# A change to a kernel

A Trainium2 kernel in raw Bass. Each change is traced through the code before it is run; then its result is given, and at the end why.

## The inputs

From the reference program:

~~~python
kernel_name = 'mk_xattn_seq_d2_seqx_r2_369d7a'
~~~

The reference program's inputs, by name, type and shape:

~~~text
x: float32 [32, 256, 512]
ctx_512: float32 [32, 256, 256]
fside_BxSxS_0: float32 [32, 256, 256]
L0_xattn_a_ln1_g: float32 [512]
L0_xattn_a_ln1_b: float32 [512]
L0_xattn_a_ln2_g: float32 [256]
L0_xattn_a_ln2_b: float32 [256]
L0_xattn_a_Wq: float32 [512, 512]
L0_xattn_a_bq: float32 [512]
L0_xattn_a_Wk: float32 [256, 512]
L0_xattn_a_bk: float32 [512]
L0_xattn_a_Wv: float32 [256, 512]
L0_xattn_a_bv: float32 [512]
L0_xattn_a_Wo: float32 [512, 512]
L0_xattn_a_bo: float32 [512]
L0_xattn_v_ln1_g: float32 [512]
L0_xattn_v_ln1_b: float32 [512]
L0_xattn_v_ln2_g: float32 [256]
L0_xattn_v_ln2_b: float32 [256]
L0_xattn_v_Wq: float32 [512, 512]
L0_xattn_v_bq: float32 [512]
L0_xattn_v_Wk: float32 [256, 512]
L0_xattn_v_bk: float32 [512]
L0_xattn_v_Wv: float32 [256, 512]
L0_xattn_v_bv: float32 [512]
L0_xattn_v_Wo: float32 [512, 512]
L0_xattn_v_bo: float32 [512]
L0_xattn_ln_g: float32 [512]
L0_xattn_ln_b: float32 [512]
L0_xattn_fc_W: float32 [512, 512]
L0_xattn_fc_b: float32 [512]
L1_xattn_Wq: float32 [512, 512]
L1_xattn_bq: float32 [512]
L1_xattn_Wk: float32 [256, 512]
L1_xattn_bk: float32 [512]
L1_xattn_Wv: float32 [256, 512]
L1_xattn_bv: float32 [512]
L1_xattn_Wo: float32 [512, 512]
L1_xattn_bo: float32 [512]
~~~

## The kernel

This version passes the check below. Parts that the changes do not touch are left out, as marked.

~~~python
from contextlib import ExitStack
import concourse.bass as bass
from concourse import mybir
F32 = mybir.dt.float32
F32R = mybir.dt.float32r
ALU = mybir.AluOpType
ACT = mybir.ActivationFunctionType
AX = mybir.AxisListType
P = 128
EPS = 1e-5
HI, LO = 0, 1
VECTORS = [(f"{k}_{name}", width) for k in ("a", "v")
           for name, width in (("g1", 512), ("g2", 256), ("bq", 512), ("bk", 512), ("bv", 512))]
VECTORS += [("1_bq", 512), ("1_bk", 512), ("1_bv", 512), ("ln_g", 512), ("ln_b", 512)]
ROWS = [("a_b1", 512), ("a_b2", 256), ("a_g1", 512), ("a_g2", 256), ("v_b1", 512), ("v_b2", 256), ("v_g1", 512),
        ("v_g2", 256), ("a_bo", 512), ("v_bo", 512), ("fc_b", 512), ("1_bo", 512)]
def build_kernel(nc, x, ctx, ctxT, fside, vectors, rows, weights, fc_W, out):
    B, L, D = x.shape
    K, C = ctx.shape[1:]
    E = weights["a"]["Wo"].shape[0]
    NT, NK, ND, NC, NE = L // P, K // P, D // P, C // P, E // P
    SCALE = float(E) ** -0.5
    ATT = ("a", "v", "1")
# ... lines 24 to 29 left out
    with ExitStack() as stack:
        def sb(name, shape, dt=F32, on=stack):
            return on.enter_context(nc.sbuf_tensor("t_" + name, shape, dt))
        def sem(name):
            return stack.enter_context(nc.semaphore(name))
        M = {k: sb(f"M_{k}", [P, 2, ND, C], F32R) for k in ATT}
# ... lines 36 to 40 left out
        bias_attn = sb("bias_attn", [P, D])
        bias_fc = sb("bias_fc", [P, D])
        bias_1 = sb("bias_1", [P, D])
        ident = sb("ident", [P, P])
        banks = [stack.enter_context(nc.psum_tensor(f"bank{j}", [P, 512], F32)) for j in range(8)]
        x_in, x_hat = (sb(n, [P, NT, D]) for n in ("x_in", "x_hat"))
        ctx_in, fside_in, ctx1_in, a_hat, v_hat = (
            sb(n, [P, NK, C]) for n in ("ctx_in", "fside_in", "ctx1_in", "a_hat", "v_hat"))
        ctxT1_in = sb("ctxT1_in", [P, NC, K])
        xT = sb("xT", [P, 2, ND, L], F32R)
        kT = {k: sb(f"kT_{k}", [P, 2, NC, K], F32R) for k in "av"}
        o_hat = sb("o_hat", [P, NT, D])
        shift, top, total, exp_bias, row_sum, inverse = (
            {k: sb(f"{n}_{k}", [P, NT]) for k in "av1"}
            for n in ("shift", "top", "total", "exp_bias", "row_sum", "inverse"))
        NS = 3 * 2
        stats, moments = sb("stats", [P, NS, 6]), sb("moments", [P, NS, 2])
        var, rstd, neg_mean, offset = (sb(n, [P, NS]) for n in ("var", "rstd", "neg_mean", "offset"))
        o_stats, o_moments = sb("o_stats", [P, NT, 6]), sb("o_moments", [P, NT, 2])
        o_var, o_rstd, o_neg_mean, o_offset = (sb(n, [P, NT]) for n in ("o_var", "o_rstd", "o_neg_mean", "o_offset"))
        power = sb("power", [P, NS])
        ones = sb("ones", [P, P])
        cols = sb("cols", [P, n_columns])
        kb, vb, qb = ({k: sb(f"{n}_{k}", [P, NE]) for k in ("a", "v")} for n in ("kb", "vb", "qb"))
        qk = {k: sb(f"qk_{k}", [P, 1]) for k in ATT}
        with ExitStack() as folding:
            row = {n: sb(f"row_{n}", [P, width], on=folding) for n, width in ROWS
                   if n[2:] in ("b1", "b2", "g2") or n == "v_bo"}
            raw = [dict(WqT=sb(f"WqT{j}", [P, NE, D], on=folding), WkT=sb(f"WkT{j}", [P, NE, C], on=folding),
                        WvT=sb(f"WvT{j}", [P, NE, C], on=folding), Wo=sb(f"Wo{j}", [P, NE, D], on=folding))
                   for j in range(2)]
            raw_fc = sb("raw_fc", [P, ND, D], on=folding)
            M_full = sb("M_full", [P, ND, C], on=folding)
            O_full = sb("O_full", [P, NC, D], on=folding)
            terms = sb("terms", [P, NE, 256], on=folding)
            u_part, row_part, row_term = (sb(n, [P, D], on=folding) for n in ("u_part", "row_part", "row_term"))
            m_part, m_term = (sb(n, [P, C], on=folding) for n in ("m_part", "m_term"))
        x_bias, o, y = (sb(n, [P, NT, D]) for n in ("x_bias", "o", "y"))
        oT, yT = (sb(n, [P, 2, ND, L], F32R) for n in ("oT", "yT"))
        kT["1"] = sb("kT_1", [P, 2, NC, K], F32R)
        rows_split, qT, pT, cT = ({k: sb(f"{n}_{k}", [P, 2, 2, 256], F32R) for k in "av1"}
                                  for n in ("rows", "qT", "pT", "cT"))
        probs = {k: sb(f"probs_{k}", [P, NT, K]) for k in "av1"}
        A0, A1, A2, F0, F1, F2, N0, N1 = banks
        names = """
            x_loaded ctx_loaded fside_loaded ctx1_loaded ctxT1_loaded out0_stored out1_stored
            q_a_done q_v_done q_1_done s_a_done s_v_done s_1_done pT_a_done pT_v_done pT_1_done
            c_a_done c_v_done c_1_done xT0_done xT1_done oT0_done oT1_done yT0_done yT1_done
# ... lines 89 to 100 left out
        """.split()
        names += [f"qk_weights_{k}" for k in ATT] + [f"vo_weights_{k}" for k in ATT]
        names += """
            columns_loaded rows_a_loaded rows_v_loaded biases_loaded fc_loaded ident_ready ones_ready
            G_done H_done u_done m_done row_done kb_ready qb_half qb_ready vb_ready qk_ready
            u_step row_added M_scaled M_high M_split O_scaled O_high O_split
            u_copied m_copied row_copied row_step m_step fc_high fc_split
        """.split()
        s = {n: sem(n) for n in names}
        def column(name, j=None):
            at, width = vector_at[name]
            return cols[:, at:at + width] if j is None else cols[:, at + j:at + j + 1]
        def kbias(k):
            return kb[k] if k in kb else column(k + "_bk")
        def qbias(k):
            return qb[k] if k in qb else column(k + "_bq")
        def vbias(k):
            return vb[k] if k in vb else column(k + "_bv")
        G_bank, H_bank, u_bank, small_bank, row_bank = banks[0:2], banks[2:4], banks[4], banks[5], banks[6]
        x_rows = x.rearrange("b (t p) d -> b p t d", p=P)
        ctx_rows = ctx.rearrange("b (t p) d -> b p t d", p=P)
        ctxT_rows = ctxT.rearrange("b (t p) d -> b p t d", p=P)
        fside_rows = fside.rearrange("b (t p) d -> b p t d", p=P)
        out_rows = out.rearrange("b (t p) d -> b p t d", p=P)
        STEPS = 2 * (NE - 1)
        block = stack.enter_context(nc.Block())
        HEAD = [(-1, "N"), (0, "NA"), (1, "NAF")]
        TAIL = [(B - 1, "AFZ"), (B, "FZ"), (B + 1, "Z")]
        def whole_program(engine, fold, iteration):
            fold(0, "a")
            fold(1, "v")
            iteration(*HEAD[0])
            fold(2, "1")
            fold(3, "fc")
            for i, stages in HEAD[1:]:
                iteration(i, stages)
            with engine.Fori(2, B - 1) as i:
                iteration(i, "NAFZ")
            for i, stages in TAIL:
                iteration(i, stages)
        @block.sync
        def _(sp):
            def load_weights(n, k, names, sem_name):
                for name in names:
                    sp.dma_start(raw[n % 2][name][:, :, :],
                                 weights[k][name].rearrange("(c p) n -> p c n", p=P)).then_inc(s[sem_name], 16)
            def spread_row(target, name, sem_name):
                sp.dma_start(target[:, :], rows[name].partition_broadcast(P)).then_inc(s[sem_name], 16)
            def fold(n, k):
                if n == 0:
                    sp.dma_start(cols[:, :], vectors).then_inc(s["columns_loaded"], 16)
                if n < 2:
                    load_weights(n, k, ("WqT", "WkT"), "qk_weights_" + k)
                    for name in ("b2", "b1", "g2"):
                        spread_row(row[f"{k}_{name}"], f"{k}_{name}", f"rows_{k}_loaded")
                    spread_row(u[k], k + "_g1", f"rows_{k}_loaded")
                    load_weights(n, k, ("WvT", "Wo"), "vo_weights_" + k)
                if n == 1:
                    for target, name in ((bias_attn, "a_bo"), (row["v_bo"], "v_bo"), (bias_1, "1_bo"), (bias_fc, "fc_b")):
                        spread_row(target, name, "biases_loaded")
                    sp.dma_start(raw_fc[:, :, :], fc_W.rearrange("(c p) n -> p c n", p=P)).then_inc(s["fc_loaded"], 16)
                if n == 2:
                    sp.wait_ge(s["G_done"], 1)
                    sp.wait_ge(s["u_step"], NE)
                    sp.wait_ge(s["m_step"], STEPS)
                    load_weights(n, k, ("WqT", "WkT"), "qk_weights_1")
                    sp.wait_ge(s["H_done"], 1)
                    sp.wait_ge(s["row_step"], STEPS)
                    load_weights(n, k, ("WvT", "Wo"), "vo_weights_1")
            def iteration(i, stages):
                n, a, f, z = i + 1, i, i - 1, i - 2
                if "F" in stages:
                    sp.wait_ge(s["rows_1_split"], f)
                    sp.dma_start(ctx1_in[:, :, :], ctx_rows[f]).then_inc(s["ctx1_loaded"], 16)
                    sp.wait_ge(s["kT_1_split"], f)
                    sp.dma_start(ctxT1_in[:, :, :], ctxT_rows[f]).then_inc(s["ctxT1_loaded"], 16)
                if "N" in stages:
                    sp.wait_ge(s["a_hat_ready"], n)
                    sp.dma_start(ctx_in[:, :, :], ctx_rows[n]).then_inc(s["ctx_loaded"], 16)
                    sp.wait_ge(s["v_hat_ready"], n)
                    sp.dma_start(fside_in[:, :, :], fside_rows[n]).then_inc(s["fside_loaded"], 16)
                    sp.wait_ge(s["x_bias_ready"], n)
                    sp.dma_start(x_in[:, :, :], x_rows[n]).then_inc(s["x_loaded"], 16)
                if "Z" in stages:
                    sp.wait_ge(s["z0_ready"], z + 1)
                    sp.dma_start(out_rows[z, :, 0], y[:, 0, :]).then_inc(s["out0_stored"], 16)
                    sp.wait_ge(s["z1_ready"], z + 1)
                    sp.dma_start(out_rows[z, :, 1], y[:, 1, :]).then_inc(s["out1_stored"], 16)
# ... lines 189 to 192 left out
        def _(pe):
            def product3(out, left, right, chunks):
                passes = [(h, g) for h, g in ((HI, HI), (HI, LO), (LO, HI))]
                for c in range(chunks):
                    for h, g in passes:
                        mm = pe.matmul(out, left(h, c), right(g, c), start=c == 0 and (h, g) == (HI, HI),
                                       stop=c == chunks - 1 and (h, g) == (LO, HI))
                return mm
            def project(bank, k, source):
                for j in range(NC):
                    mm = product3(bank[:, j * L:(j + 1) * L], lambda h, c: M[k][:, h, c, j * P:(j + 1) * P],
                                  lambda g, c: source[:, g, c, :], ND)
                return mm
            def scores(bank, k):
                for t in range(NT):
                    mm = product3(bank[:, t * K:(t + 1) * K], lambda h, c: qT[k][:, h, c, t * P:(t + 1) * P],
                                  lambda g, c: kT[k][:, g, c, :], NC)
                return mm
            def turn(bank, blocks):
                for j, b in enumerate(blocks):
                    mm = pe.transpose(bank[:, j * P:(j + 1) * P], b, ident[:, :])
                return mm
            def turned_probs(k):
                return [probs[k][:, t, c * P:(c + 1) * P] for c in range(NK) for t in range(NT)]
            def mix(bank, k):
                for j in range(NC):
                    mm = product3(bank[:, j * L:(j + 1) * L], lambda h, c: rows_split[k][:, h, c, j * P:(j + 1) * P],
                                  lambda g, c: pT[k][:, g, c, :], NK)
                return mm
            def turned(tile, half):
                return [tile[:, t, c * P:(c + 1) * P] for c in (2 * half, 2 * half + 1) for t in range(NT)]
            def attention_out(bank, t):
                for k in "av":
                    for c in range(NC):
                        for h, g in ((HI, HI), (HI, LO), (LO, HI)):
                            mm = pe.matmul(bank[:, :], cT[k][:, h, c, t * P:(t + 1) * P], Wvo[k][:, g, c, :],
                                           start=k == "a" and c == 0 and (h, g) == (HI, HI),
                                           stop=k == "v" and c == NC - 1 and (h, g) == (LO, HI))
                return mm
            def iteration(i, stages):
# ... lines 233 to 267 left out
                if "F" in stages:
                    pe.wait_ge(s["oT0_split"], f + 1)
                    pe.wait_ge(s["oT1_split"], f + 1)
                    product3(F2[:, :], lambda h, c: oT[:, h, c, 0:P],
                             lambda g, c: Wfc[:, g, c, :], ND).then_inc(s["fc0_done"], 1)
                    product3(F0[:, :], lambda h, c: oT[:, h, c, P:2 * P],
                             lambda g, c: Wfc[:, g, c, :], ND).then_inc(s["fc1_done"], 1)
                if "A" in stages:
                    pe.wait_ge(s["probs_a"], a + 1)
                    turn(A1, turned_probs("a")).then_inc(s["pT_a_done"], 1)
                    pe.wait_ge(s["probs_v"], a + 1)
                    turn(A2, turned_probs("v")).then_inc(s["pT_v_done"], 1)
                if "N" in stages:
                    pe.wait_ge(s["ident_ready"], 2)
                    pe.wait_ge(s["x_hat_ready"], n + 1)
                    if "Z" in stages:
                        pe.wait_ge(s["z0_ready"], z + 1)
                        pe.wait_ge(s["z1_ready"], z + 1)
                    turn(N0, turned(x_hat, 0)).then_inc(s["xT0_done"], 1)
                    turn(N1, turned(x_hat, 1)).then_inc(s["xT1_done"], 1)
                if "F" in stages:
                    pe.wait_ge(s["y1_ready"], f + 1)
# ... lines 290 to 298 left out
                if "F" in stages:
                    pe.wait_ge(s["yT0_split"], f + 1)
                    pe.wait_ge(s["yT1_split"], f + 1)
                    project(F0, "1", yT).then_inc(s["q_1_done"], 1)
                if "A" in stages:
                    pe.wait_ge(s["c_a_split"], a + 1)
                    pe.wait_ge(s["c_v_split"], a + 1)
                    attention_out(A2, 0).then_inc(s["attn0_done"], 1)
                if "F" in stages:
                    pe.wait_ge(s["q_1_split"], f + 1)
                    pe.wait_ge(s["kT_1_split"], f + 1)
                    scores(F1, "1").then_inc(s["s_1_done"], 1)
                if "A" in stages:
                    attention_out(A1, 1).then_inc(s["attn1_done"], 1)
                if "N" in stages:
                    pe.wait_ge(s["a_hat_ready"], n + 1)
                    pe.wait_ge(s["xT0_split"], n + 1)
                    turn(N0, [a_hat[:, t, c * P:(c + 1) * P] for c in range(NC) for t in range(NK)]).then_inc(s["kT_a_done"], 1)
                    pe.wait_ge(s["v_hat_ready"], n + 1)
                    pe.wait_ge(s["xT1_split"], n + 1)
                    turn(N1, [v_hat[:, t, c * P:(c + 1) * P] for c in range(NC) for t in range(NK)]).then_inc(s["kT_v_done"], 1)
                if "F" in stages:
                    pe.wait_ge(s["probs_1"], f + 1)
                    turn(F2, turned_probs("1")).then_inc(s["pT_1_done"], 1)
            def fold(n, k):
                def whole(out, left, right):
                    for e in range(NE):
                        mm = pe.matmul(out, left(e), right(e), start=e == 0, stop=e == NE - 1)
                    return mm
                if k == "fc":
                    pe.wait_ge(s["row_copied"], 2)
                    pe.wait_ge(s["row_step"], 4 * STEPS)
                    pe.matmul(row_bank[:, :], ones[:, :], row_part[:, :], start=True, stop=True).then_inc(s["row_done"], 1)
                    pe.wait_ge(s["fc_split"], 1)
                    pe.wait_ge(s["M_split"], 3)
                    pe.wait_ge(s["O_split"], 3)
                    pe.wait_ge(s["m_copied"], 3)
                    pe.wait_ge(s["u_copied"], 3)
                    pe.wait_ge(s["row_copied"], 3)
                    return
                w = raw[n % 2]
                pe.wait_ge(s["qk_weights_" + k], 32)
                pe.wait_ge(s["M_split"], n)
                for i in range(ND):
                    mm = whole(G_bank[i // 2][:, (i % 2) * C:(i % 2 + 1) * C],
                               lambda e: w["WqT"][:, e, i * P:(i + 1) * P], lambda e: w["WkT"][:, e, :])
                mm.then_inc(s["G_done"], 1)
                pe.wait_ge(s["vo_weights_" + k], 32)
                pe.wait_ge(s["O_scaled"], n)
                for j in range(NC):
                    mm = whole(H_bank[j][:, :], lambda e: w["WvT"][:, e, j * P:(j + 1) * P], lambda e: w["Wo"][:, e, :])
                mm.then_inc(s["H_done"], 1)
                pe.wait_ge(s["ones_ready"], 1)
                pe.wait_ge(s["u_step"], NE * (n + 1))
                pe.wait_ge(s["u_copied"], n)
                pe.matmul(u_bank[:, :], ones[:, :], u_part[:, :], start=True, stop=True).then_inc(s["u_done"], 1)
                pe.wait_ge(s["m_step"], (n + 1) * STEPS)
                pe.wait_ge(s["qk_ready"], n + 1)
                pe.wait_ge(s["m_copied"], n)
                pe.matmul(small_bank[:, NC:NC + 1], ones[:, :], qk[k][:, :], start=True, stop=True)
                for j in range(NC):
                    mm = pe.matmul(small_bank[:, j:j + 1], m_part[:, j * P:(j + 1) * P], ones[:, 0:1], start=True, stop=True)
                mm.then_inc(s["m_done"], 1)
                pe.wait_ge(s["row_step"], (n + 1) * STEPS)
                if k == "1":
                    pe.wait_ge(s["row_copied"], 1)
                pe.matmul(row_bank[:, :], ones[:, :], row_part[:, :], start=k != "v", stop=k != "a").then_inc(s["row_done"], 1)
            whole_program(pe, fold, iteration)
        def halves(tile, part, half):
            return tile[:, part, 2 * half:2 * half + 2, :].rearrange("p c l -> p (c l)")
        def flat(tile, part):
            return tile[:, part, :, :].rearrange("p c l -> p (c l)")
        @block.scalar
        def _(act):
            def high(target, bank, name, count):
                act.wait_ge(s[name + "_done"], count)
                act.copy(target, bank[:, :]).then_inc(s[name + "_high"], 1)
            def high_q(k, bank, count):
                act.wait_ge(s[f"q_{k}_done"], count)
                act.activation(qT[k][:, HI, 0, :], bank[:, 0:L], ACT.Identity, bias=m[k][:, 0:1])
                act.activation(qT[k][:, HI, 1, :], bank[:, L:2 * L], ACT.Identity,
                               bias=m[k][:, 1:2]).then_inc(s[f"q_{k}_high"], 1)
            def exponentials(k, bank, count):
                act.wait_ge(s["bias_" + k], count)
                for t in range(NT):
                    ins = act.activation(probs[k][:, t, :], bank[:, t * K:(t + 1) * K], ACT.Exp, scale=SCALE,
                                         bias=exp_bias[k][:, t:t + 1], accum_out=row_sum[k][:, t:t + 1])
                ins.then_inc(s["exp_" + k], 1)
            def iteration(i, stages):
                n, a, f, z = i + 1, i, i - 1, i - 2
                if "A" in stages:
                    high_q("a", A0, a + 1)
                if "F" in stages:
                    act.wait_ge(s["o_offset_ready"], f + 1)
                    for t in range(NT):
                        ins = act.activation(o_hat[:, t, :], o[:, t, :], ACT.Identity, bias=o_offset[:, t:t + 1],
                                             scale=o_rstd[:, t:t + 1])
                    ins.then_inc(s["o_hat_ready"], 1)
                if "Z" in stages:
                    high(flat(cT["1"], HI), F0, "c_1", z + 1)
                if "A" in stages:
                    act.wait_ge(s["a_hat_ready"], a + 1)
                    act.wait_ge(s["c_a_done"], a)
                    act.copy(flat(rows_split["a"], HI), a_hat[:, :, :].rearrange("p c l -> p (c l)")).then_inc(s["rows_a_high"], 1)
                    act.wait_ge(s["v_hat_ready"], a + 1)
                    act.wait_ge(s["c_v_done"], a)
                    act.copy(flat(rows_split["v"], HI), v_hat[:, :, :].rearrange("p c l -> p (c l)")).then_inc(s["rows_v_high"], 1)
                    high_q("v", A1, a + 1)
                if "F" in stages:
                    high(halves(oT, HI, 0), F1, "oT0", f + 1)
                    high(halves(oT, HI, 1), F2, "oT1", f + 1)
                    act.wait_ge(s["ctx1_loaded"], 16 * (f + 1))
                    act.wait_ge(s["c_1_done"], f)
                    act.copy(flat(rows_split["1"], HI), ctx1_in[:, :, :].rearrange("p c l -> p (c l)")).then_inc(s["rows_1_high"], 1)
                if "A" in stages:
                    exponentials("a", A2, a + 1)
                    exponentials("v", A0, a + 1)
                if "F" in stages:
                    act.wait_ge(s["ctxT1_loaded"], 16 * (f + 1))
                    act.wait_ge(s["s_1_done"], f)
                    act.copy(flat(kT["1"], HI), ctxT1_in[:, :, :].rearrange("p c l -> p (c l)")).then_inc(s["kT_1_high"], 1)
                if "A" in stages:
                    high(flat(pT["a"], HI), A1, "pT_a", a + 1)
                    high(flat(pT["v"], HI), A2, "pT_v", a + 1)
                if "N" in stages:
                    high(halves(xT, HI, 0), N0, "xT0", n + 1)
                    high(halves(xT, HI, 1), N1, "xT1", n + 1)
                if "F" in stages:
                    high(halves(yT, HI, 0), F1, "yT0", f + 1)
                    high(halves(yT, HI, 1), F2, "yT1", f + 1)
                if "A" in stages:
                    high(flat(cT["a"], HI), A0, "c_a", a + 1)
                    high(flat(cT["v"], HI), A1, "c_v", a + 1)
                if "F" in stages:
                    high_q("1", F0, f + 1)
                    exponentials("1", F1, f + 1)
                if "N" in stages:
                    high(flat(kT["a"], HI), N0, "kT_a", n + 1)
                    high(flat(kT["v"], HI), N1, "kT_v", n + 1)
                if "F" in stages:
                    high(flat(pT["1"], HI), F2, "pT_1", f + 1)
            def fold(n, k):
                if k == "fc":
                    act.wait_ge(s["fc_loaded"], 16)
                    for j in range(ND):
                        ins = act.activation(Wfc[:, HI, j, :], raw_fc[:, j, :], ACT.Identity, scale=column("ln_g", j))
                    ins.then_inc(s["fc_high"], 1)
                    return
                if k == "1":
                    act.wait_ge(s["G_done"], n + 1)
                    for j in range(2):
                        ins = act.copy(halves(M[k], HI, j), G_bank[j][:, :])
                    ins.then_inc(s["M_high"], 1)
                else:
                    act.wait_ge(s["M_scaled"], n + 1)
                    act.copy(flat(M[k], HI), M_full[:, :, :].rearrange("p c l -> p (c l)")).then_inc(s["M_high"], 1)
                act.wait_ge(s["H_done"], n + 1)
                act.wait_ge(s["O_split"], n)
                for j in range(NC):
                    if k == "1":
                        ins = act.copy(O_full[:, j, :], H_bank[j][:, :])
                    else:
                        ins = act.activation(O_full[:, j, :], H_bank[j][:, :], ACT.Identity, scale=column(k + "_g2", j))
                ins.then_inc(s["O_scaled"], 1)
                act.wait_ge(s["O_scaled"], n + 1)
                act.copy(flat(Wvo[k], HI), O_full[:, :, :].rearrange("p c l -> p (c l)")).then_inc(s["O_high"], 1)
            whole_program(act, fold, iteration)
        @block.vector
        def _(dve):
            def low(target, source, high, name, count):
                dve.wait_ge(s[name + "_high"], count)
                dve.tensor_tensor(target, source, high, ALU.subtract).then_inc(s[name + "_split"], 1)
            def low_q(k, bank, count):
                dve.wait_ge(s[f"q_{k}_high"], count)
                for j in range(NC):
                    ins = dve.scalar_tensor_tensor(out=qT[k][:, LO, j, :], in0=bank[:, j * L:(j + 1) * L],
                                                   scalar=m[k][:, j:j + 1], in1=qT[k][:, HI, j, :],
                                                   op0=ALU.add, op1=ALU.subtract)
                ins.then_inc(s[f"q_{k}_split"], 1)
            def softmax_bias(k, bank, count):
                dve.wait_ge(s[f"s_{k}_done"], count)
                dve.tensor_reduce(top[k][:, :], bank[:, :].rearrange("p (t l) -> p t l", t=NT), AX.X,
                                  ALU.max).then_inc(s["top_" + k], 1)
                dve.wait_ge(s["top_" + k], 2 * count - 1)
                dve.scalar_tensor_tensor(out=total[k][:, :], in0=top[k][:, :], scalar=SCALE, in1=shift[k][:, :],
                                         op0=ALU.mult, op1=ALU.add).then_inc(s["top_" + k], 1)
                dve.wait_ge(s["top_" + k], 2 * count)
                dve.tensor_tensor(exp_bias[k][:, :], shift[k][:, :], total[k][:, :],
                                  ALU.subtract).then_inc(s["bias_" + k], 1)
# ... lines 488 to 494 left out
            def add_shift(k, source):
                for t in range(NT):
                    ins = dve.tensor_tensor_reduce(o_hat[:, t, :], source[:, t, :], u[k][:, :], SCALE, u0[k][:, 0:1],
                                                   ALU.mult, ALU.add, shift[k][:, t:t + 1])
                return ins
            def iteration(i, stages):
# ... lines 501 to 522 left out
                if "Z" in stages:
                    dve.wait_ge(s["y_bias_ready"], z + 1)
                    dve.wait_ge(s["z0_done"], z + 1)
                    dve.tensor_tensor(y[:, 0, :], N0[:, :], y[:, 0, :], ALU.add).then_inc(s["z0_ready"], 1)
                if "N" in stages:
                    dve.wait_ge(s["stats_ready"], 1)
# ... lines 529 to 533 left out
                if "N" in stages:
                    dve.wait_ge(s["moments_ready"], n + 1)
                    dve.tensor_scalar(neg_mean[:, :], moments[:, :, 0], -1.0, None, ALU.mult)
                    dve.tensor_scalar(var[:, :], moments[:, :, 1], EPS, None, ALU.add).then_inc(s["var_ready"], 1)
                if "Z" in stages:
                    dve.wait_ge(s["z1_done"], z + 1)
                    dve.tensor_tensor(y[:, 1, :], N1[:, :], y[:, 1, :], ALU.add).then_inc(s["z1_ready"], 1)
                if "A" in stages:
                    softmax_bias("a", A2, a + 1)
# ... lines 543 to 545 left out
                if "F" in stages:
                    dve.wait_ge(s["o_bias_ready"], f + 1)
                    dve.wait_ge(s["fc0_done"], f + 1)
                    dve.wait_ge(s["out0_stored"], 16 * f)
                    dve.tensor_tensor(y[:, 0, :], F2[:, :], o[:, 0, :], ALU.add)
                if "N" in stages:
                    dve.wait_ge(s["x_hat_ready"], n + 1)
                    if "F" in stages:
                        dve.wait_ge(s["shift_1"], f)
                    add_shift("a", x_hat).then_inc(s["shift_a"], 1)
                if "F" in stages:
                    dve.wait_ge(s["fc1_done"], f + 1)
                    dve.wait_ge(s["out1_stored"], 16 * f)
                    dve.tensor_tensor(y[:, 1, :], F0[:, :], o[:, 1, :], ALU.add).then_inc(s["y1_ready"], 1)
                if "A" in stages:
                    low(flat(pT["a"], LO), A1[:, :], flat(pT["a"], HI), "pT_a", a + 1)
                    low(flat(pT["v"], LO), A2[:, :], flat(pT["v"], HI), "pT_v", a + 1)
                if "N" in stages:
                    low(halves(xT, LO, 0), N0[:, :], halves(xT, HI, 0), "xT0", n + 1)
                    low(halves(xT, LO, 1), N1[:, :], halves(xT, HI, 1), "xT1", n + 1)
                if "F" in stages:
                    low(halves(yT, LO, 0), F1[:, :], halves(yT, HI, 0), "yT0", f + 1)
                    low(halves(yT, LO, 1), F2[:, :], halves(yT, HI, 1), "yT1", f + 1)
                if "N" in stages:
                    dve.wait_ge(s["shift_a"], n + 1)
                    add_shift("v", x_hat).then_inc(s["shift_v"], 1)
                if "A" in stages:
# ... lines 573 to 580 left out
                if "A" in stages:
                    dve.wait_ge(s["x_bias_ready"], a + 1)
                    dve.wait_ge(s["attn0_done"], a + 1)
                    dve.tensor_tensor(o[:, 0, :], A2[:, :], x_bias[:, 0, :], ALU.add).then_inc(s["o0_ready"], 1)
                if "F" in stages:
                    dve.wait_ge(s["shift_1"], f + 1)
# ... lines 587 to 592 left out
                if "A" in stages:
                    dve.wait_ge(s["attn1_done"], a + 1)
                    dve.tensor_tensor(o[:, 1, :], A1[:, :], x_bias[:, 1, :], ALU.add).then_inc(s["o1_ready"], 1)
                    dve.wait_ge(s["o1_ready"], a + 1)
                    dve.bn_stats(o_stats[:, 1, :], o[:, 1, :]).then_inc(s["o_stats_ready"], 1)
                    dve.wait_ge(s["o_stats_ready"], 1)
                    dve.wait_ge(s["o_stats_ready"], a + 1)
                    for t in range(NT):
                        ins = dve.bn_aggr(o_moments[:, t, :], o_stats[:, t, :])
                    ins.then_inc(s["o_moments_ready"], 1)
                    dve.wait_ge(s["o_moments_ready"], a + 1)
                    dve.tensor_scalar(o_neg_mean[:, :], o_moments[:, :, 0], -1.0, None, ALU.mult)
                    dve.tensor_scalar(o_var[:, :], o_moments[:, :, 1], EPS, None, ALU.add).then_inc(s["o_var_ready"], 1)
                if "F" in stages:
                    low(flat(pT["1"], LO), F2[:, :], flat(pT["1"], HI), "pT_1", f + 1)
                if "N" in stages:
                    low(flat(kT["a"], LO), N0[:, :], flat(kT["a"], HI), "kT_a", n + 1)
                    low(flat(kT["v"], LO), N1[:, :], flat(kT["v"], HI), "kT_v", n + 1)
            def fold(n, k):
                if k == "fc":
                    dve.wait_ge(s["fc_high"], 1)
                    for j in range(ND):
                        ins = dve.scalar_tensor_tensor(out=Wfc[:, LO, j, :], in0=raw_fc[:, j, :], scalar=column("ln_g", j),
                                                       in1=Wfc[:, HI, j, :], op0=ALU.mult, op1=ALU.subtract)
                    ins.then_inc(s["fc_split"], 1)
                    dve.wait_ge(s["row_done"], 4)
                    dve.tensor_tensor(bias_fc[:, :], row_bank[:, :], bias_fc[:, :], ALU.add).then_inc(s["row_copied"], 1)
                    return
                normed = k in kb
                w = raw[n % 2]
                dve.wait_ge(s["columns_loaded"], 16)
                dve.wait_ge(s["qk_weights_" + k], 32)
                def sums(target, matrix, vector, first, chunks, done):
                    width = vector.shape[-1]
                    for j, e in enumerate(chunks):
                        term = terms[:, j * width // 256:(j + 1) * width // 256, :].rearrange("p a b -> p (a b)")
                        ins = dve.tensor_tensor_reduce(term, matrix[:, e, :], vector[:, :], 1.0, first[:, e:e + 1],
                                                       ALU.mult, ALU.add, target[:, e:e + 1])
                    ins.then_inc(s[done], 1)
                    dve.wait_ge(s[done], n + 1)
                if normed:
                    dve.wait_ge(s[f"rows_{k}_loaded"], 64)
                    sums(kb[k], w["WkT"], row[k + "_b2"], column(k + "_bk"), range(NE), "kb_ready")
                    sums(qb[k], w["WqT"], row[k + "_b1"], column(k + "_bq"), (0, 1), "qb_half")
                    sums(qb[k], w["WqT"], row[k + "_b1"], column(k + "_bq"), (2, 3), "qb_ready")
                    dve.wait_ge(s["vo_weights_" + k], 32)
                    sums(vb[k], w["WvT"], row[k + "_b2"], column(k + "_bv"), range(NE), "vb_ready")
                dve.tensor_tensor_reduce(terms[:, 0, 0:NE], qbias(k)[:, :], kbias(k)[:, :], 1.0, 0.0,
                                         ALU.mult, ALU.add, qk[k][:, :]).then_inc(s["qk_ready"], 1)
                dve.wait_ge(s["qk_ready"], n + 1)
                dve.wait_ge(s["u_done"], n)
                dve.tensor_scalar(u_part[:, :], w["WqT"][:, 0, :], kbias(k)[:, 0:1], None,
                                  ALU.mult).then_inc(s["u_step"], 1)
                for e in range(1, NE):
                    dve.wait_ge(s["u_step"], NE * n + e)
                    ins = dve.scalar_tensor_tensor(out=u_part[:, :], in0=w["WqT"][:, e, :], scalar=kbias(k)[:, e:e + 1],
                                                   in1=u_part[:, :], op0=ALU.mult, op1=ALU.add)
                    ins.then_inc(s["u_step"], 1)
                dve.wait_ge(s["G_done"], n + 1)
                if normed:
# ... lines 653 to 658 left out
                    dve.tensor_tensor(flat(M[k], LO), M_full[:, :, :].rearrange("p c l -> p (c l)"), flat(M[k], HI),
                                      ALU.subtract).then_inc(s["M_split"], 1)
                else:
                    dve.wait_ge(s["M_high"], n + 1)
                    for j in range(2):
                        ins = dve.tensor_tensor(halves(M[k], LO, j), G_bank[j][:, :], halves(M[k], HI, j), ALU.subtract)
                    ins.then_inc(s["M_split"], 1)
                dve.wait_ge(s["M_split"], n + 1)
                dve.wait_ge(s["u_done"], n + 1)
                if normed:
                    dve.tensor_tensor(u[k][:, :], u_bank[:, :], u[k][:, :], ALU.mult).then_inc(s["u_copied"], 1)
                else:
                    dve.tensor_copy(u[k][:, :], u_bank[:, :]).then_inc(s["u_copied"], 1)
                dve.wait_ge(s["m_done"], n + 1)
                if normed:
                    dve.tensor_tensor(m[k][:, :], small_bank[:, 0:NC], column(k + "_g2"), ALU.mult)
                else:
                    dve.tensor_copy(m[k][:, :], small_bank[:, 0:NC])
                dve.tensor_scalar(u0[k][:, :], small_bank[:, NC:NC + 1], SCALE, None, ALU.mult).then_inc(s["m_copied"], 1)
                dve.wait_ge(s["O_high"], n + 1)
                dve.tensor_tensor(flat(Wvo[k], LO), O_full[:, :, :].rearrange("p c l -> p (c l)"), flat(Wvo[k], HI),
                                  ALU.subtract).then_inc(s["O_split"], 1)
                if k != "a":
                    dve.wait_ge(s["biases_loaded"], 64)
                    bias = bias_attn if k == "v" else bias_1
                    if k == "v":
                        dve.tensor_tensor(bias[:, :], bias[:, :], row["v_bo"][:, :], ALU.add).then_inc(s["row_added"], 1)
                        dve.wait_ge(s["row_added"], 1)
                    dve.wait_ge(s["row_done"], n + 1)
                    dve.tensor_tensor(bias[:, :], row_bank[:, :], bias[:, :], ALU.add).then_inc(s["row_copied"], 1)
            whole_program(dve, fold, iteration)
        @block.gpsimd
        def _(pool):
            pool.memset(ones[:, :], 1.0).then_inc(s["ones_ready"], 1)
            pool.memset(ident[:, :], 0.0).then_inc(s["ident_ready"], 1)
            pool.wait_ge(s["ident_ready"], 1)
# ... lines 695 to 698 left out
            def normalise(target, source, scale, shift, t):
                return pool.tensor_scalar(target[:, t, :], source[:, t, :], scale, shift, ALU.mult, ALU.add)
            def low(target, source, high, name, count):
                pool.wait_ge(s[name + "_high"], count)
                pool.tensor_tensor(target, source, high, ALU.subtract).then_inc(s[name + "_split"], 1)
            def iteration(i, stages):
                n, a, f, z = i + 1, i, i - 1, i - 2
                if "F" in stages:
                    pool.wait_ge(s["o_var_ready"], f + 1)
                    pool.tensor_tensor(o_rstd[:, :], o_var[:, :], power[:, 0:NT], ALU.pow).then_inc(s["o_rstd_ready"], 1)
                    pool.wait_ge(s["o_rstd_ready"], f + 1)
                    pool.tensor_tensor(o_offset[:, :], o_neg_mean[:, :], o_rstd[:, :], ALU.mult).then_inc(s["o_offset_ready"], 1)
                if "A" in stages:
                    pool.wait_ge(s["x_loaded"], 16 * (a + 1))
                    pool.wait_ge(s["o1_ready"], a)
                    for t in range(NT):
                        ins = pool.tensor_tensor(x_bias[:, t, :], x_in[:, t, :], bias_attn[:, :], ALU.add)
                    ins.then_inc(s["x_bias_ready"], 1)
                    low(flat(rows_split["a"], LO), a_hat[:, :, :].rearrange("p c l -> p (c l)"), flat(rows_split["a"], HI), "rows_a", a + 1)
                    low(flat(rows_split["v"], LO), v_hat[:, :, :].rearrange("p c l -> p (c l)"), flat(rows_split["v"], HI), "rows_v", a + 1)
                if "F" in stages:
                    pool.wait_ge(s["o_hat_ready"], f + 1)
                    for t in range(NT):
                        ins = pool.tensor_tensor(o[:, t, :], o[:, t, :], bias_fc[:, :], ALU.add)
                    ins.then_inc(s["o_bias_ready"], 1)
                    low(flat(rows_split["1"], LO), ctx1_in[:, :, :].rearrange("p c l -> p (c l)"), flat(rows_split["1"], HI), "rows_1", f + 1)
                if "N" in stages:
                    pool.wait_ge(s["var_ready"], n + 1)
                    pool.tensor_tensor(rstd[:, :], var[:, :], power[:, :], ALU.pow).then_inc(s["rstd_ready"], 1)
                    pool.wait_ge(s["rstd_ready"], n + 1)
                    pool.tensor_tensor(offset[:, :], neg_mean[:, :], rstd[:, :], ALU.mult).then_inc(s["offset_ready"], 1)
                    pool.wait_ge(s["power_set"], 1)
                    pool.wait_ge(s["offset_ready"], n + 1)
                    pool.wait_ge(s["xT1_done"], n)
                    pool.wait_ge(s["shift_v"], n)
                    for t in range(NT):
                        ins = normalise(x_hat, x_in, rstd[:, t:t + 1], offset[:, t:t + 1], t)
                    ins.then_inc(s["x_hat_ready"], 1)
                    pool.wait_ge(s["power_set"], 1)
                    pool.wait_ge(s["rows_a_split"], n)
                    pool.wait_ge(s["kT_a_done"], n)
                    for t in range(NK):
                        ins = normalise(a_hat, ctx_in, rstd[:, NT + t:NT + t + 1], offset[:, NT + t:NT + t + 1], t)
                    ins.then_inc(s["a_hat_ready"], 1)
                    pool.wait_ge(s["power_set"], 1)
                    pool.wait_ge(s["rows_v_split"], n)
                    pool.wait_ge(s["kT_v_done"], n)
                    for t in range(NK):
                        ins = normalise(v_hat, fside_in, rstd[:, NT + NK + t:NT + NK + t + 1],
                                        offset[:, NT + NK + t:NT + NK + t + 1], t)
                    ins.then_inc(s["v_hat_ready"], 1)
                if "F" in stages:
                    low(flat(kT["1"], LO), ctxT1_in[:, :, :].rearrange("p c l -> p (c l)"), flat(kT["1"], HI), "kT_1", f + 1)
                    pool.wait_ge(s["yT1_done"], f + 1)
                    pool.wait_ge(s["shift_1"], f + 1)
                    for t in range(NT):
                        ins = pool.tensor_tensor(y[:, t, :], y[:, t, :], bias_1[:, :], ALU.add)
                    ins.then_inc(s["y_bias_ready"], 1)
            def weighted_sum(part, term, matrix, vector, before, step):
                def times(target, e):
                    column_e = vector[:, e:e + 1].to_broadcast([P, target.shape[-1]])
                    return pool.tensor_tensor(target[:, :], matrix[:, e, :], column_e, ALU.mult)
                times(part, 0)
                for e in range(1, NE):
                    times(term, e).then_inc(s[step], 1)
                    pool.wait_ge(s[step], before + 2 * e - 1)
                    ins = pool.tensor_tensor(part[:, :], part[:, :], term[:, :], ALU.add)
                    ins.then_inc(s[step], 1)
                    pool.wait_ge(s[step], before + 2 * e)
            def fold(n, k):
                w = raw[n % 2]
                if k == "fc":
                    pool.wait_ge(s["fc_loaded"], 16)
                    pool.wait_ge(s["row_done"], 3)
                    weighted_sum(row_part, row_term, raw_fc, column("ln_b"), STEPS * n, "row_step")
                    return
                pool.wait_ge(s["columns_loaded"], 16)
                pool.wait_ge(s["qk_weights_" + k], 32)
                if k in kb:
                    pool.wait_ge(s["qb_ready"], n + 1)
                pool.wait_ge(s["m_done"], n)
                weighted_sum(m_part, m_term, w["WkT"], qbias(k), STEPS * n, "m_step")
                pool.wait_ge(s["vo_weights_" + k], 32)
                if k in kb:
                    pool.wait_ge(s["vb_ready"], n + 1)
                pool.wait_ge(s["row_done"], n)
                weighted_sum(row_part, row_term, w["Wo"], vbias(k), STEPS * n, "row_step")
            whole_program(pool, fold, iteration)
def kernel(**inputs):
    import numpy as np
    import concourse.bacc as bacc
    from concourse.bass_utils import run_bass_kernel_spmd
    nc = bacc.Bacc("TRN2", target_bir_lowering=False, num_devices=1)
    arrays = {}
    def dram(name, a):
        arrays[name] = np.ascontiguousarray(a)
        return nc.dram_tensor(name, arrays[name].shape, mybir.dt.from_np(arrays[name].dtype), kind="ExternalInput").ap()
    prefix = {"a": "L0_xattn_a_", "v": "L0_xattn_v_", "1": "L1_xattn_"}
    source = {"ln1_g": "g1", "ln1_b": "b1", "ln2_g": "g2", "ln2_b": "b2"}
    named = {f"{k}_{source.get(name, name)}": np.asarray(inputs[prefix[k] + name])
             for k in "av1" for name in (*source, "bq", "bk", "bv", "bo") if prefix[k] + name in inputs}
    named |= {name: np.asarray(inputs["L0_xattn_" + name]) for name in ("ln_g", "ln_b", "fc_b")}
    vectors = dram("vectors", np.concatenate([named[n].reshape(-1, P).T for n, _ in VECTORS], axis=1))
    rows = {n: dram("row_" + n, named[n]) for n, _ in ROWS}
    weights = {}
    for k in "av1":
        Wq, Wk, Wv, Wo = (np.asarray(inputs[prefix[k] + n]) for n in ("Wq", "Wk", "Wv", "Wo"))
        own = {"WqT": Wq.T, "WkT": Wk.T, "WvT": Wv.T, "Wo": Wo}
        weights[k] = {n: dram(f"{n}_{k}", w) for n, w in own.items()}
    x = dram("x", inputs["x"])
    ctx = dram("ctx", inputs["ctx_512"])
    ctxT = dram("ctxT", np.asarray(inputs["ctx_512"]).transpose(0, 2, 1))
    fside = dram("fside", inputs["fside_BxSxS_0"])
    fc_W = dram("fc_W", inputs["L0_xattn_fc_W"])
    out = nc.dram_tensor("out", x.shape, F32, kind="ExternalOutput").ap()
    build_kernel(nc, x, ctx, ctxT, fside, vectors, rows, weights, fc_W, out)
    result = run_bass_kernel_spmd(nc, [arrays], core_ids=[0])
    return result.results[0]["out"]
~~~

## The check

Each version is built for the chip and then run in the instruction-level simulator with its race detector on. The run must end, and the outputs must be finite and agree with the reference within bounds. A version can fail by a data race, a semaphore race, a deadlock, NaN or inf, wrong values, a read of memory that it has not written, or a refusal by the build. The simulator fills memory that was never written with NaN and refuses most reads of bytes that still belong to an earlier tile.

## Change 1, to the kernel above

~~~diff
--- before.py
+++ after.py
@@ -64,19 +64,21 @@
         kb, vb, qb = ({k: sb(f"{n}_{k}", [P, NE]) for k in ("a", "v")} for n in ("kb", "vb", "qb"))
         qk = {k: sb(f"qk_{k}", [P, 1]) for k in ATT}
         with ExitStack() as folding:
+            raw_fc = sb("raw_fc", [P, ND, D], on=folding)
+            row_part, row_term = (sb(n, [P, D], on=folding) for n in ("row_part", "row_term"))
             row = {n: sb(f"row_{n}", [P, width], on=folding) for n, width in ROWS
                    if n[2:] in ("b1", "b2", "g2") or n == "v_bo"}
             raw = [dict(WqT=sb(f"WqT{j}", [P, NE, D], on=folding), WkT=sb(f"WkT{j}", [P, NE, C], on=folding),
                         WvT=sb(f"WvT{j}", [P, NE, C], on=folding), Wo=sb(f"Wo{j}", [P, NE, D], on=folding))
                    for j in range(2)]
-            raw_fc = sb("raw_fc", [P, ND, D], on=folding)
             M_full = sb("M_full", [P, ND, C], on=folding)
             O_full = sb("O_full", [P, NC, D], on=folding)
             terms = sb("terms", [P, NE, 256], on=folding)
-            u_part, row_part, row_term = (sb(n, [P, D], on=folding) for n in ("u_part", "row_part", "row_term"))
+            u_part = sb("u_part", [P, D], on=folding)
             m_part, m_term = (sb(n, [P, C], on=folding) for n in ("m_part", "m_term"))
-        x_bias, o, y = (sb(n, [P, NT, D]) for n in ("x_bias", "o", "y"))
-        oT, yT = (sb(n, [P, 2, ND, L], F32R) for n in ("oT", "yT"))
+        y = sb("y", [P, NT, D])
+        yT, oT = (sb(n, [P, 2, ND, L], F32R) for n in ("yT", "oT"))
+        x_bias, o = (sb(n, [P, NT, D]) for n in ("x_bias", "o"))
         kT["1"] = sb("kT_1", [P, 2, NC, K], F32R)
         rows_split, qT, pT, cT = ({k: sb(f"{n}_{k}", [P, 2, 2, 256], F32R) for k in "av1"}
                                   for n in ("rows", "qT", "pT", "cT"))
@@ -117,6 +119,7 @@
         def vbias(k):
             return vb[k] if k in vb else column(k + "_bv")
         G_bank, H_bank, u_bank, small_bank, row_bank = banks[0:2], banks[2:4], banks[4], banks[5], banks[6]
+        fc_row_bank = banks[3]
         x_rows = x.rearrange("b (t p) d -> b p t d", p=P)
         ctx_rows = ctx.rearrange("b (t p) d -> b p t d", p=P)
         ctxT_rows = ctxT.rearrange("b (t p) d -> b p t d", p=P)
@@ -124,18 +127,19 @@
         out_rows = out.rearrange("b (t p) d -> b p t d", p=P)
         STEPS = 2 * (NE - 1)
         block = stack.enter_context(nc.Block())
-        HEAD = [(-1, "N"), (0, "NA"), (1, "NAF")]
+        HEAD = [(-1, "N"), (-1, "T"), (0, "NTA"), (1, "NTAF")]
         TAIL = [(B - 1, "AFZ"), (B, "FZ"), (B + 1, "Z")]
         def whole_program(engine, fold, iteration):
             fold(0, "a")
             fold(1, "v")
             iteration(*HEAD[0])
             fold(2, "1")
+            iteration(*HEAD[1])
+            iteration(*HEAD[2])
             fold(3, "fc")
-            for i, stages in HEAD[1:]:
-                iteration(i, stages)
+            iteration(*HEAD[3])
             with engine.Fori(2, B - 1) as i:
-                iteration(i, "NAFZ")
+                iteration(i, "NTAFZ")
             for i, stages in TAIL:
                 iteration(i, stages)
         @block.sync
@@ -147,10 +151,11 @@
             def spread_row(target, name, sem_name):
                 sp.dma_start(target[:, :], rows[name].partition_broadcast(P)).then_inc(s[sem_name], 16)
             def fold(n, k):
+                if n < 2:
+                    load_weights(n, k, ("WkT", "WqT"), "qk_weights_" + k)
                 if n == 0:
                     sp.dma_start(cols[:, :], vectors).then_inc(s["columns_loaded"], 16)
                 if n < 2:
-                    load_weights(n, k, ("WqT", "WkT"), "qk_weights_" + k)
                     for name in ("b2", "b1", "g2"):
                         spread_row(row[f"{k}_{name}"], f"{k}_{name}", f"rows_{k}_loaded")
                     spread_row(u[k], k + "_g1", f"rows_{k}_loaded")
@@ -277,7 +282,7 @@
                     turn(A1, turned_probs("a")).then_inc(s["pT_a_done"], 1)
                     pe.wait_ge(s["probs_v"], a + 1)
                     turn(A2, turned_probs("v")).then_inc(s["pT_v_done"], 1)
-                if "N" in stages:
+                if "T" in stages:
                     pe.wait_ge(s["ident_ready"], 2)
                     pe.wait_ge(s["x_hat_ready"], n + 1)
                     if "Z" in stages:
@@ -310,7 +315,7 @@
                     scores(F1, "1").then_inc(s["s_1_done"], 1)
                 if "A" in stages:
                     attention_out(A1, 1).then_inc(s["attn1_done"], 1)
-                if "N" in stages:
+                if "T" in stages:
                     pe.wait_ge(s["a_hat_ready"], n + 1)
                     pe.wait_ge(s["xT0_split"], n + 1)
                     turn(N0, [a_hat[:, t, c * P:(c + 1) * P] for c in range(NC) for t in range(NK)]).then_inc(s["kT_a_done"], 1)
@@ -326,15 +331,9 @@
                         mm = pe.matmul(out, left(e), right(e), start=e == 0, stop=e == NE - 1)
                     return mm
                 if k == "fc":
-                    pe.wait_ge(s["row_copied"], 2)
                     pe.wait_ge(s["row_step"], 4 * STEPS)
-                    pe.matmul(row_bank[:, :], ones[:, :], row_part[:, :], start=True, stop=True).then_inc(s["row_done"], 1)
+                    pe.matmul(fc_row_bank[:, :], ones[:, :], row_part[:, :], start=True, stop=True).then_inc(s["row_done"], 1)
                     pe.wait_ge(s["fc_split"], 1)
-                    pe.wait_ge(s["M_split"], 3)
-                    pe.wait_ge(s["O_split"], 3)
-                    pe.wait_ge(s["m_copied"], 3)
-                    pe.wait_ge(s["u_copied"], 3)
-                    pe.wait_ge(s["row_copied"], 3)
                     return
                 w = raw[n % 2]
                 pe.wait_ge(s["qk_weights_" + k], 32)
@@ -363,6 +362,12 @@
                 if k == "1":
                     pe.wait_ge(s["row_copied"], 1)
                 pe.matmul(row_bank[:, :], ones[:, :], row_part[:, :], start=k != "v", stop=k != "a").then_inc(s["row_done"], 1)
+                if k == "1":
+                    pe.wait_ge(s["m_copied"], 3)
+                    pe.wait_ge(s["u_copied"], 3)
+                    pe.wait_ge(s["M_split"], 3)
+                    pe.wait_ge(s["O_split"], 3)
+                    pe.wait_ge(s["row_copied"], 2)
             whole_program(pe, fold, iteration)
         def halves(tile, part, half):
             return tile[:, part, 2 * half:2 * half + 2, :].rearrange("p c l -> p (c l)")
@@ -420,7 +425,7 @@
                 if "A" in stages:
                     high(flat(pT["a"], HI), A1, "pT_a", a + 1)
                     high(flat(pT["v"], HI), A2, "pT_v", a + 1)
-                if "N" in stages:
+                if "T" in stages:
                     high(halves(xT, HI, 0), N0, "xT0", n + 1)
                     high(halves(xT, HI, 1), N1, "xT1", n + 1)
                 if "F" in stages:
@@ -432,7 +437,7 @@
                 if "F" in stages:
                     high_q("1", F0, f + 1)
                     exponentials("1", F1, f + 1)
-                if "N" in stages:
+                if "T" in stages:
                     high(flat(kT["a"], HI), N0, "kT_a", n + 1)
                     high(flat(kT["v"], HI), N1, "kT_v", n + 1)
                 if "F" in stages:
@@ -560,7 +565,7 @@
                 if "A" in stages:
                     low(flat(pT["a"], LO), A1[:, :], flat(pT["a"], HI), "pT_a", a + 1)
                     low(flat(pT["v"], LO), A2[:, :], flat(pT["v"], HI), "pT_v", a + 1)
-                if "N" in stages:
+                if "T" in stages:
                     low(halves(xT, LO, 0), N0[:, :], halves(xT, HI, 0), "xT0", n + 1)
                     low(halves(xT, LO, 1), N1[:, :], halves(xT, HI, 1), "xT1", n + 1)
                 if "F" in stages:
@@ -605,7 +610,7 @@
                     dve.tensor_scalar(o_var[:, :], o_moments[:, :, 1], EPS, None, ALU.add).then_inc(s["o_var_ready"], 1)
                 if "F" in stages:
                     low(flat(pT["1"], LO), F2[:, :], flat(pT["1"], HI), "pT_1", f + 1)
-                if "N" in stages:
+                if "T" in stages:
                     low(flat(kT["a"], LO), N0[:, :], flat(kT["a"], HI), "kT_a", n + 1)
                     low(flat(kT["v"], LO), N1[:, :], flat(kT["v"], HI), "kT_v", n + 1)
             def fold(n, k):
@@ -616,7 +621,7 @@
                                                        in1=Wfc[:, HI, j, :], op0=ALU.mult, op1=ALU.subtract)
                     ins.then_inc(s["fc_split"], 1)
                     dve.wait_ge(s["row_done"], 4)
-                    dve.tensor_tensor(bias_fc[:, :], row_bank[:, :], bias_fc[:, :], ALU.add).then_inc(s["row_copied"], 1)
+                    dve.tensor_tensor(bias_fc[:, :], fc_row_bank[:, :], bias_fc[:, :], ALU.add).then_inc(s["row_copied"], 1)
                     return
                 normed = k in kb
                 w = raw[n % 2]
~~~

### Trace

1. Hunks in order.
- Hunk 1 puts raw_fc, row_part and row_term first in the folding region. After the region it allocates y, then yT and oT, then x_bias and o.
- Hunk 2 adds `fc_row_bank = banks[3]` (the bank also named F0, and H_bank[1]).
- Hunk 3 splits a stage "T" out of "N", runs (-1,"T") and (0,"NTA") after fold(2), and moves fold(3,"fc") after iteration 0.
- Hunk 4 loads WkT before WqT, and both before cols.
- Hunks 5, 6, 9 to 12 rename the transposes and splits of xT and kT (banks N0, N1) to "T".
- Hunk 7 makes PE's fc fold write fc_row_bank and drops six waits; hunk 8 puts five waits after fold 2's row matmul.
- Hunk 13 makes DVE read fc_row_bank.

2. Layout, KiB per partition from the start of folding (D=512, C=K=L=256, NE=ND=4, NT=NC=2).
Folding tiles: raw_fc 0-8, row_part 8-10, row_term 10-12. The rows follow: a_b1 12-14, a_b2 14-15, a_g2 15-16, v_b1 16-18, v_b2 18-19, v_g2 19-20, v_bo 20-22.
raw[0]: WqT0 22-30, WkT0 30-34, WvT0 34-38, Wo0 38-46. raw[1] is 46-70, then M_full 70-74, O_full 74-78, terms 78-82, u_part 82-84, m_part and m_term 84-86.
Later tiles: y 0-4, yT 4-12, oT 12-20, x_bias 20-24, o 24-28, kT_1 28-32, rows_split 32-44, qT 44-56, pT 56-68, cT 68-80, probs 80-86.
So y and yT cover exactly the tiles that the fc fold still needs. x_bias covers v_bo and the first 2 KiB of WqT0, which is `WqT[:, 0, :]`. The sizes are unchanged, so space is no issue.

3. PSUM: is N0 free at (-1,"T")? N0 is banks[6], the row_bank. PE's row matmul of fold 2 is followed by `pe.wait_ge(s["row_copied"], 2)`. Fold 1 and fold 2 each increment that once on DVE, so the second copy has read the bank. N1 is banks[7], which no fold uses. A0 and A1 are the G banks (M_split 3), A2 and F0 the H banks (O_split 3), F1 and F2 the u and small banks (u_copied 3, m_copied 3). All of these waits precede PE's iteration 0.

4. fc_row_bank is F0. PE's fc matmul comes after iteration 0 "NTA"; the printed uses of F0 belong to F or Z, which that iteration lacks. DVE reads F0 on row_done 4. PE's next printed F0 write, fc1 in iteration 1, waits for oT1_split, which DVE issues after its fc fold. That closes in the printed code; PE's and DVE's iteration lines are partly left out.

5. Deadlock check. In (-1,"T"), PE waits x_hat_ready 1, which Pool set in (-1,"N"). ACT and DVE then split xT, after which PE's xT0_split 1 and xT1_split 1 are met and kT follows. Pool's iteration 0 with n=1 needs xT1_done 1, kT_a_done 1, kT_v_done 1 and shift_v 1, none of which depends on the fc fold. Pool's fc fold needs row_done 3, from PE's fold 2. No cycle appears. Hunk 4 keeps the count of 32 on qk_weights and the wait of 16 on columns_loaded.

6. y and yT: DVE first writes y in iteration 1 after its own fc fold, whose `row_done` 4 wait follows PE's read of row_part and Pool's row_step 24. ACT's read of raw_fc is behind fc_high. Those overlays are ordered.

7. Overlays written by iteration 0. ACT starts with high_q("a"), which waits q_a_done 1. PE issues that after its five waits, so qT, rows_split, probs, pT and cT come after fold 2 on PE and DVE, and after Pool's sums through m_step 18 and row_step 18. DVE's o write waits attn0_done. Pool's low on rows_split waits rows_a_high. All of these are behind PE.

8. Does the same hold for x_bias? It is Pool's first write in iteration 0, a=0:
`pool.wait_ge(s["x_loaded"], 16 * (a + 1))` is 16, met by the load in (-1,"N").
`pool.wait_ge(s["o1_ready"], a)` is 0.
Then `pool.tensor_tensor(x_bias[:, t, :], ...)`: t=0 writes 20-22 (v_bo), t=1 writes 22-24 (`WqT0[:, 0, :]`).
In fold 2, `w = raw[n % 2]` is raw[0]. It is read by PE for G, `lambda e: w["WqT"][:, e, i * P:(i + 1) * P]` with e=0, and by DVE, `dve.tensor_scalar(u_part[:, :], w["WqT"][:, 0, :], ...)`.

9. What does Pool know of these reads? Its fold(2) waits are columns_loaded, qk_weights_1 32, m_done 2, its own m_step, vo_weights_1 32, row_done 2 and its own row_step. k is "1", so the qb_ready and vb_ready waits are skipped.
m_done 2 and row_done 2 come from PE's fold 1. vo_weights_1 comes from SP behind G_done 1, u_step 4, m_step 6, H_done 1 and row_step 6, all fold 0 values. var_ready 1 in (-1,"N") comes from DVE before its fold 2.
So neither G_done 3 nor u_step 9 stands behind any Pool wait.

10. Before the change, Pool ran its fc fold first, with `pool.wait_ge(s["row_done"], 3)`. PE gives that third increment after G of fold 2 and after u_step 12, which would have ordered PE's and DVE's reads. In the new order that wait comes after iteration 0, and x_bias now lies over WqT0. The (-1,"T") stage adds nothing for Pool. The engines run independently and synchronise only through semaphores, as the Trainium skill's architecture page states, so Pool's x_bias may overwrite WqT0 while PE or DVE reads it.

11. The v_bo half: DVE reads v_bo in fold 1, ahead of its (-1,"N") work that gives var_ready, which Pool waits on. DVE's write of bias_attn is also in fold 1, ahead of var_ready. Those two have a chain; the WqT0 half has none.

12. Weighing. Pool has long sums in fold 2, so on a typical schedule the reads may finish first and the values may be right. The order is nevertheless missing: the write to x_bias[:, 1, :] against fold 2's WqT0 reads on PE and DVE. A detector that demands an ordering chain should report it. No deadlock or build fault was found. The forecast is a data race; a pass remains possible if only accesses that overlap in time are flagged.

Verdict before the run: it fails with a data race (chance of passing: 19 in 100).

### Result

The version failed with a data race.

~~~text
RaceCondition: Single-core race (core 0)
WRITE(t_x_bias) without proper synchronization with prior op READ(t_WqT0) which is PE instruction #59, but this WRITE is only synchronized with PE instructions through #58.
Prior Instruction I-258 :  PE Matmult wait:S[M_split]>=2 out=[dt.float32@bank0_set:[[512, 128], [1, 256]]] in=[dt.float32@t_WkT0_set:[[1024, 128], [1, 256]], dt.float32@t_WqT0_set:[[2048, 128], [1, 128]]] start_tensor_calc=True stop_tensor_calc=False tile_size=(128, 128) tile_position=(0, 0) 
Current Instruction I-2557 :  PL TensorTensor out=[dt.float32@t_x_bias_set+512:[[1024, 128], [1, 512]]] in=[dt.float32@t_x_in_set+512:[[1024, 128], [1, 512]], dt.float32@t_bias_attn_set:[[512, 128], [1, 512]]] op=AluOpType.add  update:S[x_bias_ready]++1
~~~

## Trying a fix

Steps 8 to 10 found this fault: Pool's write of t_x_bias at +512 meets the t_WqT0 read by PE #59, fold 2's first G matmul. The repair must give Pool G_done 3 for PE's reads and u_step 12 for DVE's.

~~~diff
--- before.py
+++ after.py
@@ -789,4 +789,7 @@
                 pool.wait_ge(s["row_done"], n)
                 weighted_sum(row_part, row_term, w["Wo"], vbias(k), STEPS * n, "row_step")
+                if k == "1":
+                    pool.wait_ge(s["G_done"], n + 1)
+                    pool.wait_ge(s["u_step"], NE * (n + 1))
             whole_program(pool, fold, iteration)
 def kernel(**inputs):
~~~

At n = 2 Pool waits for G_done 3 and u_step 12, the final values of both, so both sets of WqT0 reads precede x_bias. Neither value needs a later Pool instruction, so no cycle is added. The other overlays written in iteration 0 stand behind PE's waits after fold 2, and those of y and yT behind the fc fold. A second fault in the left-out lines remains the main risk, a modest one. Chance of passing: 86 in 100.

The patched version failed with a data race.

~~~text
RaceCondition: Single-core race (core 0)
READ(t_bias_fc) without proper synchronization with prior op WRITE(t_bias_fc) which is DVE instruction #178, but this READ is only synchronized with DVE instructions through #177.
Prior Instruction I-2003 : DVE TensorTensor wait:S[row_done]>=4 out=[dt.float32@t_bias_fc_set:[[512, 128], [1, 512]]] in=[dt.float32@bank3_set:[[512, 128], [1, 512]], dt.float32@t_bias_fc_set:[[512, 128], [1, 512]]] op=AluOpType.add  update:S[row_copied]++1
Current Instruction I-2612 :  PL TensorTensor wait:S[o_hat_ready]>=1 out=[dt.float32@t_o_set:[[1024, 128], [1, 512]]] in=[dt.float32@t_o_set:[[1024, 128], [1, 512]], dt.float32@t_bias_fc_set:[[512, 128], [1, 512]]] op=AluOpType.add 
~~~

### A second try, on top of the first

The first fault is gone; this one was hidden behind it. Pool's READ of t_bias_fc, in its first F iteration, is synchronised with DVE only through #177, but the WRITE is DVE #178, the fc fold's addition, which raises row_copied to 3. The change dropped `pe.wait_ge(s["row_copied"], 3)`, and the five waits moved into fold 2 stop at 2. The old wait stood before iteration 0 on PE, so every result of PE there carried the write's order onward. Now Pool's fc fold waits only for fc_loaded, row_done 3 and its own row_step, and o_hat_ready 1 does not carry #178. Pool must learn of row_copied 3. Its own wait after the fc sums supplies that without holding PE. bias_1 needs no mend: its write raises row_copied to 2, for which PE waits before yT1_done.

~~~diff
--- before.py
+++ after.py
@@ -777,4 +777,5 @@
                     pool.wait_ge(s["row_done"], 3)
                     weighted_sum(row_part, row_term, raw_fc, column("ln_b"), STEPS * n, "row_step")
+                    pool.wait_ge(s["row_copied"], 3)
                     return
                 pool.wait_ge(s["columns_loaded"], 16)
~~~

Pool reads bias_fc only after DVE #178. The new wait follows row_step 24, which PE needs for row_done 4, and Pool has by then issued all of iteration 0, so PE and DVE can reach their fc folds without it: no deadlock. The third increment is the last. What remains is F0, where PE's next write likely stands behind DVE's oT1_split, and any further order that the dropped wait carried through left-out lines. Chance of passing: 84 in 100.

The patched version passed the check.

The run confirms that both missing orders are supplied; the patched version was not run on a chip. Each wait has Pool wait for the accesses themselves, so this is a cure. Placed after the fc sums, the wait for `row_copied` 3 also holds Pool's iteration 1 work ahead of the `bias_fc` read; beside `o_hat_ready` it would hold less. "the five waits moved into fold 2 stop at 2" is false: four ask for 3, and only `row_copied` stops at 2. Nor must the repair give `u_step` 12: `x_bias` covers only `WqT0[:, 0, :]`, whose last read on DVE is the instruction that raises `u_step` to 9, so 9 would do. F0's order rests on left-out lines.

## Why change 1 failed

The rule, from the code and the message: a write over reused memory must be ordered after every earlier read and write of those bytes, and a read after the last write; between engines that order is a semaphore chain.

In the passing kernel `x_bias` lay at the region's start, over row tiles. Pool's fc fold, with its wait for `row_done` 3, stood before iteration 0.

The second order was held on PE, though not there alone: its fc fold waited for `row_copied` 3 before iteration 0, and DVE's fc fold stood before DVE's iteration 0, which raises the `o_var_ready` 1 that Pool waits for. Pool had no wait of its own for `bias_fc`; whatever it learned from PE's later results included DVE's addition.

The architecture page says engines run independently and synchronise only through semaphores, so a chip could feed overwritten weights to G, or add a `bias_fc` that lacks its last term (not run).

The trace in hindsight. Steps 8 to 10 decided the first fault. The result settles the doubt in step 12 whether the checker needs overlap in time: it asks for a chain. One risk went unasked: step 1 counts the dropped waits, but no step follows the loss of `row_copied` 3 to Pool's `bias_fc` read in iteration 1. The second run failed on exactly that read. The first try's forecast looked for a further fault in left-out lines, yet this write, this read and the deleted wait are all printed. Steps 4 and 7 also lean on partly left-out iteration lines; the patched version's pass showed no fault there.

To carry over. When tiles are re-laid over dead ones and a stage is moved ahead of a fold, list for each overlay every engine's last access to the overlaid bytes of the old tile, and check that the new writer waits for its completion, directly or through a chain. Follow each deleted wait to the later reads and writes it ordered on other engines.
